# A change to a kernel

A Trainium2 kernel in raw Bass. Each change is traced through the code before it is run; then its result is given, and at the end why.

## The inputs

From the reference program:

~~~python
kernel_name = 'mk_audio_tower_d1_tok_audfeat256_r4_1d9ae4'
~~~

The reference program's inputs, by name, type and shape:

~~~text
x: float32 [64, 64, 375]
L0_tok_w: float32 [1, 64]
L0_tok_b: float32 [1]
L0_attn_Q: float32 [8, 32, 64]
L0_attn_K: float32 [8, 32, 64]
L0_attn_VO: float32 [8, 64, 64]
L0_ffn_W1: float32 [64, 256]
L0_ffn_b1: float32 [256]
L0_ffn_Wg: float32 [256, 8]
L0_ffn_bg: float32 [8]
L0_ffn_Wd: float32 [8, 256, 64]
L0_ffn_bd: float32 [8, 64]
~~~

## The kernel

This version passes the check below.

~~~python
from contextlib import ExitStack
import concourse.bass as bass
from concourse import mybir
F32 = mybir.dt.float32
F32R = mybir.dt.float32r
I32 = mybir.dt.int32
BF16 = mybir.dt.bfloat16
ALU = mybir.AluOpType
ACT = mybir.ActivationFunctionType
AX = mybir.AxisListType
def audio_tower_kernel(nc, x, tok_w, tok_b, Q, K, VO, W1, b1, Wg, bg, Wd, bd, out):
    B, F, T_RAW = x.shape
    WIN = 8
    NW = -(-T_RAW // WIN)
    T = NW * WIN
    H, R, _ = Q.shape
    HID = W1.shape[1]
    E = Wg.shape[1]
    NPAIR = B // 2
    P = 128
    TP = 64
    NQ = 4
    QP = NPAIR // NQ
    NR = QP // 2
    HC = H // 2
    LNW = QP * NW
    NSTEP = NPAIR // 2
    G4 = 4 * NW
    QS = NSTEP // NQ
    NF = 8
    FT = 8 * NW
    HCH = HID // P
    STARTS = [0, P, FT - P]
    SKIP = 2 * P - (FT - P)
    EC = E * F
    EPS = 1e-5
    WARM = 4
    COARSE = -(1 << 12)
    with ExitStack() as ctx:
        def sb(name, shape, dt=F32):
            return ctx.enter_context(nc.sbuf_tensor(name, shape, dt))
        def ps(name, shape):
            return ctx.enter_context(nc.psum_tensor(name, shape, F32))
        def sem(name):
            return ctx.enter_context(nc.semaphore(name))
        x_sb = sb("x_sb", [P, NPAIR, T])
        wcol = sb("wcol", [P, 1])
        eps = sb("eps", [P, 1])
        tokb = sb("tokb", [P, 1])
        wscore = sb("wscore", [P, QP * (96 + 2)])
        sel = sb("sel", [96, QP, P], BF16)
        ident = sb("ident", [P, P])
        mean64 = sb("mean64", [P, P])
        ones3 = sb("ones3", [96, P], BF16)
        wmax = sb("wmax", [96, NW])
        wmaxb = sb("wmaxb", [96, NW])
        wexp = sb("wexp", [96, NQ, T])
        wsum = sb("wsum", [96, NW])
        wrec = sb("wrec", [96, NQ, NW])
        wrest = [sb(f"wrest{s}", [96, T]) for s in range(2)]
        wmid = [sb(f"wmid{s}", [96, T], BF16) for s in range(2)]
        wpieces = sb("wpieces", [96, NQ, T], BF16)
        wbc = sb("wbc", [P, 2, 2, T])
        prod = sb("prod", [P, 2, 2, T])
        hT = sb("hT", [P, NPAIR, NW])
        xnT = sb("xnT", [P, NPAIR, NW])
        xn_coarse = sb("xn_coarse", [P, NPAIR, NW])
        xn_fine = sb("xn_fine", [P, NPAIR, NW])
        cen = sb("cen", [P, LNW])
        sq = sb("sq", [P, LNW])
        rstd = sb("rstd", [P, LNW])
        q_sb = sb("q_sb", [R, H, F])
        k_sb = sb("k_sb", [R, H, 2, F])
        XG = [sb(f"XG{s}", [P, 4, NW], F32R) for s in range(2)]
        mm_coarse = sb("mm_coarse", [P, HC * P], F32R)
        mm_fine = sb("mm_fine", [P, HC * P], F32R)
        VOg = sb("VOg", [P, 4, F])
        XT = [sb(f"XT{s}", [P, 4, P]) for s in range(2)]
        XB = [sb(f"XB{s}", [P, 4, P]) for s in range(2)]
        G = [sb(f"G{s}", [P, HC, G4]) for s in range(2)]
        rmax = sb("rmax", [P, 16])
        D = sb("D", [P, 16, NW])
        Ex = sb("Ex", [P, 16, NW])
        rsum = sb("rsum", [P, 16])
        rrec = [sb(f"rrec{s}", [P, 16]) for s in range(2)]
        Pn = [sb(f"Pn{s}", [P, 16, TP]) for s in range(2)]
        PT = sb("PT", [P, 4, G4])
        C = sb("C", [P, 4, 4, NW])
        w1_sb = sb("w1_sb", [P, HID])
        w1_coarse = sb("w1_coarse", [P, HID], F32R)
        w1_fine = sb("w1_fine", [P, HID], F32R)
        b1_sb = sb("b1_sb", [P, HCH])
        wg_sb = sb("wg_sb", [P, HCH, E])
        bg_sb = sb("bg_sb", [P, E])
        wd_sb = sb("wd_sb", [P, HCH, E, F])
        w_bits = sb("w_bits", [P, HCH * EC], I32)
        w1_bits = sb("w1_bits", [P, HID], I32)
        wd_coarse = sb("wd_coarse", [P, HCH, EC], F32R)
        wd_fine = sb("wd_fine", [P, HCH, EC], F32R)
        bdrow = sb("bdrow", [96, EC])
        bdmid = sb("bdmid", [96, EC], BF16)
        bd3 = sb("bd3", [96, EC], BF16)
        rank = sb("rank", [P, E])
        hq = [sb(f"hq{s}", [F, FT]) for s in range(2)]
        xq = [sb(f"xq{s}", [P, FT], F32R) for s in range(2)]
        Hs = [sb(f"Hs{s}", [P, HCH, FT]) for s in range(2)]
        h_coarse = [sb(f"h_coarse{s}", [P, HCH, FT], F32R) for s in range(2)]
        h_fine = [sb(f"h_fine{s}", [P, HCH, FT], F32R) for s in range(2)]
        lg = sb("lg", [P, 3, E])
        lmax = sb("lmax", [P, 3])
        ld = sb("ld", [P, 3, E])
        le = sb("le", [P, 3, E])
        lsum = sb("lsum", [P, 3])
        lrec = sb("lrec", [P, 3])
        lscore = sb("lscore", [P, 3, E])
        lbest = sb("lbest", [P, 3])
        lmask = sb("lmask", [P, 3, E])
        gate = sb("gate", [P, 3, E])
        z = x_sb[:, :, :].rearrange("p n t -> p (n t)")[:, 0:2 * EC].rearrange("p (s e f) -> p s e f", s=2, e=E)
        ysel = sb("ysel", [P, 3, F])
        osb = [sb(f"osb{s}", [P, 3, F]) for s in range(2)]
        bank = ps("bank", [P, 8, 512])
        psScore = [bank[0:96, i, 0:T] for i in range(NQ)]
        psMM = bank[:, 4, :]
        psW = bank[:, 6:8, 0:T]
        psLN = bank[:, 7, 0:LNW]
        psG = bank[:, 0:2, :]
        psT = bank[:, 0:2, :]
        psS = bank[:, 2:4, :]
        psO = bank[:, 2, 0:2 * NW]
        psC = bank[:, 4:6, :]
        psH = [bank[:, i, 0:FT] for i in (0, 1)]
        psL = [bank[:, i, 0:3 * E] for i in (2, 3)]
        psR = [bank[:, i, 64:64 + 3 * F] for i in (2, 3)]
        psY = [bank[:, i, :] for i in (4, 5, 6)]
        NX = 8
        s_x = [sem(f"s_x{i}") for i in range(NX)]
        s_wload = sem("s_wload")
        s_aload = sem("s_aload")
        s_fload = sem("s_fload")
        s_bdload = sem("s_bdload")
        ALOADS = 16 * (3 + 4)
        FLOADS = 16 * (5 + HCH)
        s_zero = sem("s_zero")
        s_vz = sem("s_vz")
        s_pz = sem("s_pz")
        s_sel = sem("s_sel")
        s_idt = sem("s_idt")
        s_wsc = sem("s_wsc")
        s_rank = sem("s_rank")
        s_warm = sem("s_warm")
        s_score = sem("s_score")
        s_wmax, s_wmaxb, s_wsub, s_wexp, s_wsum, s_wrec, s_wprob = [
            sem(n) for n in ("s_wmax", "s_wmaxb", "s_wsub", "s_wexp", "s_wsum", "s_wrec", "s_wprob")]
        s_wpc = sem("s_wpc")
        s_wpool = sem("s_wpool")
        s_wbc = sem("s_wbc")
        s_wcp = sem("s_wcp")
        s_prod = sem("s_prod")
        s_prodp = sem("s_prodp")
        s_pool = sem("s_pool")
        s_mm = sem("s_mm")
        s_mmc = sem("s_mmc")
        s_mmb = sem("s_mmb")
        s_wbits = sem("s_wbits")
        s_wcoarse = sem("s_wcoarse")
        s_wfine = sem("s_wfine")
        s_mean = sem("s_mean")
        s_cen = sem("s_cen")
        s_sq = sem("s_sq")
        s_var = sem("s_var")
        s_ln = sem("s_ln")
        s_rstd = sem("s_rstd")
        s_nrm = sem("s_nrm")
        s_crs = sem("s_crs")
        s_xn = sem("s_xn")
        s_xt = [sem(f"s_xt{i}") for i in range(2)]
        s_xg = [sem(f"s_xg{i}") for i in range(2)]
        s_g = sem("s_g")
        s_gev = sem("s_gev")
        s_s = sem("s_s")
        s_xtr = sem("s_xtr")
        s_xb = sem("s_xb")
        s_max = sem("s_max")
        s_sub = sem("s_sub")
        s_exp = sem("s_exp")
        s_sum = sem("s_sum")
        s_rec = sem("s_rec")
        s_pn = sem("s_pn")
        s_t = sem("s_t")
        s_pt = sem("s_pt")
        s_c = sem("s_c")
        s_cev = sem("s_cev")
        s_o = sem("s_o")
        s_res = sem("s_res")
        s_bd = sem("s_bd")
        s_xq = [sem(f"s_xq{i}") for i in range(2)]
        s_h = sem("s_h")
        s_gelu = sem("s_gelu")
        s_hc = sem("s_hc")
        s_hf = sem("s_hf")
        s_lg = sem("s_lg")
        s_y = sem("s_y")
        s_lgb, s_lmax, s_lsub, s_gexp, s_lsum, s_lrec, s_lscore, s_lbest, s_lmask, s_gate = [
            sem(n) for n in ("s_lgb", "s_lmax", "s_lsub", "s_gexp", "s_lsum", "s_lrec", "s_lscore", "s_lbest",
                             "s_lmask", "s_gate")]
        s_z = sem("s_z")
        s_ys = sem("s_ys")
        s_fin = sem("s_fin")
        s_out = [sem(f"s_out{i}") for i in range(2)]
        def after(eng, s, v):
            if not isinstance(v, int) or v > 0:
                eng.wait_ge(s, v)
        def steps(eng, first, last, lo, hi, body):
            for k in range(first, lo):
                body(k, k % 2, k // 2)
            if hi > lo:
                assert (hi + 1 - lo) % 2 == 0
                with eng.Fori(0, (hi + 1 - lo) // 2) as i:
                    for s in range(lo, lo + 2):
                        body(i * 2 + s, s % 2, i + s // 2)
            for k in range(max(hi, lo - 1) + 1, last + 1):
                body(k, k % 2, k // 2)
        def attention_steps(eng, step, before_loop=lambda: None):
            step(-2, 0, 1, 5)
            step(-1, 1, 1, 6)
            step(0, 0, 1, 3)
            before_loop()
            with eng.Fori(2, NQ) as q:
                for j in range(QS):
                    step(q * QS + (j + 1 - 2 * QS), (j + 1) % 2, q, j)
            for k in range(2 * QS + 1, NSTEP + 1):
                step(k, k % 2, SECOND_LN.get(k), 4 if k in SECOND_LN else None)
        def link(eng, ins, s, n):
            ins.then_inc(s, 1)
            eng.wait_ge(s, n)
        def split3(eng, src, rest, mid, pieces, s, n):
            link(eng, eng.tensor_copy(pieces, src), s, n + 1)
            link(eng, eng.tensor_tensor(rest, src, pieces, ALU.subtract), s, n + 2)
            link(eng, eng.tensor_copy(mid, rest), s, n + 3)
            link(eng, eng.tensor_copy(pieces[32:64], mid[32:64]), s, n + 4)
            link(eng, eng.tensor_tensor(pieces[64:96], rest[64:96], mid[64:96], ALU.subtract), s, n + 5)
        SECOND_LN = {9: 0, 10: 1, 13: 2}
        LATE_SCALES = {9: (NQ - 1, NQ - 1), 10: (NQ, 0), 11: (NQ + 1, 1), 14: (NQ + 2, 2)}
        def runs(k, n=NSTEP):
            return not isinstance(k, int) or 0 <= k < n
        def at(k, n):
            return slice(k, k + n) if isinstance(k, int) else bass.ds(k, n)
        block = ctx.enter_context(nc.Block())
        @block.sync
        def _(sp):
            xv = x.rearrange("(p b) f t -> (b f) p t", b=2)
            per = NPAIR // NX
            for i in range(NX):
                sp.dma_start(x_sb[:, i * per:(i + 1) * per, 0:T_RAW], xv[:, i * per:(i + 1) * per, :]).then_inc(s_x[i], 16)
            def load_x(k, s):
                after(sp, s_xtr, k - 1)
                for half, src in enumerate((xn_coarse, xn_fine)):
                    dst = XG[s][half * F:half * F + F, :, :].bitcast(F32).rearrange("p (r b) t -> p r b t", b=2)
                    for b2 in range(2):
                        sp.dma_start(dst[:, :, b2, :], src[b2 * F:b2 * F + F, at(k * 2, 2), :]).then_inc(s_xg[s], 16)
                dst = XT[s][:, :, :].rearrange("p (r b) c -> p r b c", b=2)
                for b2 in range(2):
                    for par in range(2):
                        sp.dma_start(dst[par * TP:par * TP + F, :, b2, par * TP:par * TP + NW],
                                     xnT[b2 * F:b2 * F + F, at(k * 2, 2), :]).then_inc(s_xt[s], 16)
            sp.wait_ge(s_zero, 1)
            sp.wait_ge(s_xn, 1)
            for k in range(QS):
                load_x(k, k % 2)
            with sp.Fori(1, NQ) as q:
                sp.wait_ge(s_xn, q + 1)
                for j in range(QS):
                    load_x(q * QS + j, j % 2)
            def load_xq(k, s, h):
                sp.wait_ge(s_xn, h + (NQ + 1))
                after(sp, s_lg, k - 1)
                for to, src in ((xq[s][0:F, :].bitcast(F32), xn_coarse), (xq[s][F:P, :].bitcast(F32), xn_fine),
                                (hq[s][:, :], hT)):
                    dst = to.rearrange("p (r b t) -> p r b t", b=2, t=NW)
                    for b2 in range(2):
                        sp.dma_start(dst[:, :, b2, :], src[b2 * F:b2 * F + F, at(k * 4, 4), :]).then_inc(s_xq[s], 16)
            steps(sp, 0, NF - 1, 2, NF - 1, load_xq)
        @block.gpsimd
        def _(pool):
            pool.memset(ident[:, :], 0.0).then_inc(s_pz, 1)
            pool.memset(sel[:, :, :], 0.0).then_inc(s_pz, 1)
            pool.wait_ge(s_pz, 2)
            pool.affine_select(out=ident[:, :], in_=ident[:, :], compare_op=ALU.not_equal, fill=1.0,
                               base=0, pattern=[[-1, P]], channel_multiplier=1).then_inc(s_idt, 1)
            for j in range(3):
                pool.wait_ge(s_idt if j == 0 else s_sel, max(j, 1))
                v = sel[32 * j:32 * j + 32, :, :].rearrange("q i (b f) -> q i b f", b=2)
                pool.affine_select(out=v, in_=v, compare_op=ALU.not_equal, fill=1.0, base=0,
                                   pattern=[[-2, QP], [-1, 2], [0, F]], channel_multiplier=1).then_inc(s_sel, 1)
            pool.wait_ge(s_sel, 3)
            for s in range(2):
                pool.memset(Pn[s][:, :, :], 0.0).then_inc(s_pz, 1)
            pool.wait_ge(s_pz, 4)
            for e in range(E):
                pool.memset(rank[:, e:e + 1], float(E - e)).then_inc(s_rank, 1)
            def round_products(n, s, direct=0):
                pool.wait_ge(s_wcp, n + 1)
                after(pool, s_pool, n - 1)
                pool.tensor_tensor(prod[:, s, direct:2, :], x_sb[:, at(n * 2 + direct, 2 - direct), :],
                                   wbc[:, s, direct:2, :], ALU.mult).then_inc(s_prodp, 1)
            def normalise(k, s):
                pool.wait_ge(s_rec, k + 1)
                after(pool, s_t, k - 1)
                pool.tensor_tensor(Pn[s][:, :, 0:NW], Ex[:, :, :],
                                   rrec[s][:, :].unsqueeze(2).to_broadcast([P, 16, NW]),
                                   ALU.mult).then_inc(s_pn, 1)
            def step(k, s, q=None, slot=None):
                if slot in (1, 2):
                    round_products(q * NR + 2 * (slot - 1), 0)
                if runs(k + 1):
                    normalise(k + 1, 1 - s)
                if slot in (1, 2):
                    round_products(q * NR + 2 * (slot - 1) + 1, 1)
                if slot in (5, 6):
                    round_products(q * NR + slot - 3, slot - 5)
            for n in range(NR):
                round_products(n, n % 2, direct=1)
            def window_weights(q):
                pool.wait_ge(s_wrec, q + 1)
                v = wexp[:, q, :].rearrange("p (w k) -> p w k", k=WIN)
                n = 6 * (q - 2)
                link(pool, pool.tensor_tensor(v, v, wrec[:, q, :].unsqueeze(2).to_broadcast([96, NW, WIN]), ALU.mult), s_wpool, n + 1)
                split3(pool, wexp[:, q, :], wrest[1][:, :], wmid[1][:, :], wpieces[:, q, :], s_wpool, n + 1)
            def fine_weights():
                pool.wait_ge(s_wbits, 2)
                for f, w, bits in ((w1_fine[:, :], w1_sb[:, :], w1_bits),
                                   (wd_fine[:, :, :].rearrange("p c m -> p (c m)"),
                                    wd_sb[:, :, :, :].rearrange("p c e f -> p (c e f)"), w_bits)):
                    pool.tensor_tensor(f, w, bits[:, :].bitcast(F32), ALU.subtract).then_inc(s_wfine, 1)
            for n in range(2):
                round_products(NR + n, n)
            window_weights(2)
            def before_loop():
                window_weights(3)
                fine_weights()
            attention_steps(pool, step, before_loop)
            pool.wait_ge(s_bdload, 48)
            split3(pool, bdrow[:, :], z[0:96, 0, :, :].rearrange("p e c -> p (e c)"), bdmid[:, :], bd3[:, :], s_bd, 0)
            def fine_hidden(k, s):
                pool.wait_ge(s_hc, k + 1)
                after(pool, s_y, 3 * (k - 1))
                pool.tensor_tensor(h_fine[s][:, :, :], Hs[s][:, :, :], h_coarse[s][:, :, :], ALU.subtract).then_inc(s_hf, 1)
            def store(k, s, _):
                if runs(k + 1, NF):
                    fine_hidden(k + 1, 1 - s)
                pool.wait_ge(s_fin, k + 1)
                o = out.rearrange("b t c -> (b t) c")[at(k * FT, FT), :]
                pool.dma_start(o[0:2 * P, :].rearrange("(j p) c -> p j c", p=P), osb[s][:, 0:2, :]).then_inc(s_out[s], 16)
                pool.dma_start(o[2 * P:FT, :], osb[s][SKIP:P, 2, :]).then_inc(s_out[s], 16)
            fine_hidden(0, 0)
            steps(pool, 0, NF - 1, 1, NF - 2, store)
            for s in range(2):
                pool.wait_ge(s_out[s], 32 * (NF // 2))
        @block.scalar
        def _(act):
            for b2 in range(2):
                act.dma_start(wcol[b2 * F:b2 * F + F, :], tok_w.rearrange("o f -> f o")).then_inc(s_wload, 16)
            act.dma_start(tokb[:, :], tok_b.rearrange("(o a) -> o a", a=1).to_broadcast([P, 1])).then_inc(s_wload, 16)
            act.dma_start(q_sb[:, :, :], Q.rearrange("h r d -> r h d")).then_inc(s_aload, 16)
            for copy in range(2):
                act.dma_start(k_sb[:, :, copy, :], K.rearrange("h r d -> r h d")).then_inc(s_aload, 16)
            vov = VO.rearrange("(cc c2 par) d e -> c2 d cc par e", c2=2, par=2)
            for c2 in range(2):
                for cc in range(2):
                    act.dma_start(VOg[c2 * F:c2 * F + F, 2 * cc:2 * cc + 2, :], vov[c2, :, cc]).then_inc(s_aload, 16)
            for half in range(2):
                act.dma_start(w1_sb[half * F:half * F + F, :], W1).then_inc(s_fload, 16)
            act.dma_start(b1_sb[:, :], b1.rearrange("(c p) -> p c", p=P), allow_slow_non_contiguous=True).then_inc(s_fload, 16)
            act.dma_start(wg_sb[:, :, :], Wg.rearrange("(c p) e -> p c e", p=P)).then_inc(s_fload, 16)
            act.dma_start(bg_sb[:, :], bg.rearrange("(o e) -> o e", o=1).to_broadcast([P, E])).then_inc(s_fload, 16)
            for c in range(HCH):
                act.dma_start(wd_sb[:, c, :, :], Wd[:, c * P:(c + 1) * P, :].rearrange("e p c -> p e c")).then_inc(s_fload, 16)
            act.wait_ge(s_vz, 4)
            for j in range(3):
                act.dma_start(bdrow[32 * j:32 * j + 1, :], bd.rearrange("(o e) c -> o (e c)", o=1)).then_inc(s_bdload, 16)
            act.preload_act_table_set("natural_log_exp_and_others")
            def window_exp(q):
                act.wait_ge(s_wsub, q + 1)
                nc.scalar.activation(wexp[:, q, :], wexp[:, q, :], ACT.Exp).then_inc(s_wexp, 1)
            def copy_weights(n, s, direct=0):
                act.wait_ge(s_wbc, n + 1)
                after(act, s_prodp, n - 1)
                nc.scalar.copy(wbc[:, s, direct:2, :], psW[:, direct:2, :]).then_inc(s_wcp, 1)
            def square(n):
                act.wait_ge(s_cen, n + 1)
                nc.scalar.activation(sq[:, :], cen[:, :], ACT.Square).then_inc(s_sq, 1)
            def inverse_root(n):
                act.wait_ge(s_var, n + 1)
                nc.scalar.activation(sq[:, :], psLN, ACT.Ln, bias=eps[:, 0:1]).then_inc(s_ln, 1)
                act.wait_ge(s_ln, n + 1)
                nc.scalar.activation(rstd[:, :], sq[:, :], ACT.Exp, scale=-0.5).then_inc(s_rstd, 1)
            def evac_g(k, s):
                after(act, s_s, k - 1)
                for a in range(2):
                    act.wait_ge(s_g, k * 2 + (a + 1))
                    nc.scalar.copy(G[s][:, 2 * a:2 * a + 2, :].rearrange("p c n -> p (c n)"), psG[:, a, 0:2 * G4]).then_inc(s_gev, 1)
            def exp(k):
                act.wait_ge(s_sub, k + 1)
                after(act, s_pn, k)
                nc.scalar.activation(Ex[:, :, :], D[:, :, :], ACT.Exp, scale=float(F) ** -0.5).then_inc(s_exp, 1)
            def evac_t(k):
                act.wait_ge(s_t, k + 1)
                after(act, s_c, k)
                nc.scalar.copy(PT[:, :, :].rearrange("p b (g t) -> p (b g) t", t=NW),
                               psT.rearrange("p k (g t) -> p (k g) t", t=TP)[:, :, 0:NW]).then_inc(s_pt, 1)
            def evac_c(k):
                act.wait_ge(s_c, k + 1)
                after(act, s_o, k)
                nc.scalar.copy(C[:, :, :, :].rearrange("p (k b) g t -> p k b (g t)", k=2),
                               psC[:, :, 0:2 * G4].rearrange("p k (b n) -> p k b n", b=2)).then_inc(s_cev, 1)
            def step(k, s, q=None, slot=None):
                ln = q + NQ if slot == 4 else q
                if runs(k + 2):
                    evac_g(k + 2, s)
                if runs(k + 1):
                    exp(k + 1)
                if runs(k):
                    evac_t(k)
                if slot == 1 or slot == 2:
                    copy_weights(q * NR + 2 * (slot - 1), 0)
                if slot == 3 or slot == 4:
                    square(ln)
                if runs(k):
                    evac_c(k)
                if slot == 5 or slot == 6:
                    copy_weights(q * NR + slot - 3, slot - 5)
                if slot == 1 or slot == 2:
                    copy_weights(q * NR + 2 * (slot - 1) + 1, 1)
                if slot == 3 or slot == 4:
                    inverse_root(ln)
            window_exp(0)
            window_exp(1)
            for n in range(NR):
                copy_weights(n, n % 2, direct=1)
            square(0)
            inverse_root(0)
            window_exp(2)
            for n in range(2):
                copy_weights(NR + n, n)
            window_exp(3)
            for n, (c, bits) in enumerate(((w1_coarse[:, :], w1_bits), (wd_coarse[:, :, :].rearrange("p c m -> p (c m)"), w_bits))):
                act.wait_ge(s_wbits, n + 1)
                nc.scalar.copy(c, bits[:, :].bitcast(F32)).then_inc(s_wcoarse, 1)
            attention_steps(act, step)
            square(2 * NQ - 1)
            inverse_root(2 * NQ - 1)
            def gelu(k, s):
                act.wait_ge(s_h, k + 1)
                after(act, s_y, 3 * (k - 1))
                for c in range(HCH):
                    nc.scalar.activation(Hs[s][:, c, :], psH[c], ACT.Gelu, bias=b1_sb[:, c:c + 1]).then_inc(s_gelu, 1)
            def gate_exp(k):
                act.wait_ge(s_lsub, k + 1)
                nc.scalar.activation(le[:, :, :], ld[:, :, :], ACT.Exp).then_inc(s_gexp, 1)
            def coarse_hidden(k, s):
                act.wait_ge(s_gelu, k * 2 + 2)
                after(act, s_y, 3 * (k - 1))
                nc.scalar.copy(h_coarse[s][:, :, :], Hs[s][:, :, :]).then_inc(s_hc, 1)
            act.wait_ge(s_fload, FLOADS)
            act.preload_act_table_set("gelu_and_others")
            gelu(0, 0)
            coarse_hidden(0, 0)
            def fstep(k, s, _):
                act.preload_act_table_set("exp_and_others")
                gate_exp(k)
                if runs(k + 1, NF):
                    act.preload_act_table_set("gelu_and_others")
                    gelu(k + 1, 1 - s)
                    coarse_hidden(k + 1, 1 - s)
            steps(act, 0, NF - 1, 1, NF - 2, fstep)
        @block.vector
        def _(dve):
            def coarse(bits, v):
                return nc.vector.tensor_scalar(bits, v.bitcast(I32), COARSE, None, ALU.bitwise_and)
            nc.vector.memset(prod[:, 0, 0, :], 0.0).then_inc(s_wsc, 1)
            nc.vector.memset(wscore[:, :], 0.0).then_inc(s_wsc, 1)
            nc.vector.memset(x_sb[:, :, T_RAW:T], 0.0).then_inc(s_wsc, 1)
            nc.vector.memset(eps[:, :], EPS).then_inc(s_wsc, 1)
            dve.wait_ge(s_wsc, 4)
            dve.wait_ge(s_wload, 48)
            for b2 in range(2):
                dst = wscore[b2 * F:b2 * F + F, :].rearrange("p (i c) -> p i c", c=98)[:, :, b2:b2 + 65:32]
                nc.vector.tensor_copy(dst, wcol[b2 * F:b2 * F + F, :].unsqueeze(2).to_broadcast([F, QP, 3])).then_inc(s_wsc, 1)
            for v in (XT[0][:, :, :], XT[1][:, :, :]):
                nc.vector.memset(v, 0.0).then_inc(s_vz, 1)
            nc.vector.memset(bdrow[:, :], 0.0).then_inc(s_vz, 1)
            nc.vector.memset(mean64[:, :], 0.0).then_inc(s_vz, 1)
            dve.wait_ge(s_vz, 4)
            for b2 in range(2):
                nc.vector.memset(mean64[b2 * F:b2 * F + F, b2 * F:b2 * F + F], 1.0 / F).then_inc(s_vz, 1)
            dve.wait_ge(s_vz, 6)
            nc.vector.memset(ones3[:, :], 1.0).then_inc(s_zero, 1)
            win = "p (w k) -> p w k"
            def window_max(q):
                n = q + 1
                dve.wait_ge(s_score, n)
                sq_ = psScore[q].rearrange(win, k=WIN)
                link(dve, nc.vector.tensor_reduce(wmax[:, :], sq_, AX.X, ALU.max), s_wmax, n)
                link(dve, nc.vector.tensor_scalar(wmaxb[:, :], wmax[:, :], tokb[0:96, 0:1], None, ALU.add), s_wmaxb, n)
                nc.vector.scalar_tensor_tensor(
                    out=wexp[:, q, :].rearrange(win, k=WIN), in0=sq_, scalar=tokb[0:96, 0:1],
                    in1=wmaxb[:, :].unsqueeze(2).to_broadcast([96, NW, WIN]), op0=ALU.add,
                    op1=ALU.subtract).then_inc(s_wsub, 1)
            def window_sums(q):
                n = q + 1
                dve.wait_ge(s_wexp, n)
                link(dve, nc.vector.tensor_reduce(wsum[:, :], wexp[:, q, :].rearrange(win, k=WIN), AX.X, ALU.add), s_wsum, n)
                link(dve, nc.vector.reciprocal(wrec[:, q, :], wsum[:, :]), s_wrec, n)
            def window_weights(q):
                link(dve, nc.vector.tensor_tensor(wexp[:, q, :].rearrange(win, k=WIN), wexp[:, q, :].rearrange(win, k=WIN),
                                                  wrec[:, q, :].unsqueeze(2).to_broadcast([96, NW, WIN]), ALU.mult), s_wprob, q + 1)
                split3(dve, wexp[:, q, :], wrest[0][:, :], wmid[0][:, :], wpieces[:, q, :], s_wpc, q * 5)
            def direct_product(n, s):
                dve.wait_ge(s_wbc, n + 1)
                after(dve, s_pool, n - 1)
                if n == 0:
                    dve.wait_ge(s_warm, WARM)
                nc.vector.tensor_tensor(prod[:, s, 0, :], x_sb[:, 2 * n, :], psW[:, 0, :], ALU.mult).then_inc(s_prod, 1)
            def pool_round(n, s):
                if isinstance(n, int) and n < NR:
                    dve.wait_ge(s_prod, n + 1)
                dve.wait_ge(s_prodp, n + 1)
                nc.vector.tensor_reduce(hT[:, at(n * 2, 2), :], prod[:, s, :, :].rearrange("p j (w k) -> p j w k", k=WIN),
                                        AX.X, ALU.add).then_inc(s_pool, 1)
            def quarter(t, q):
                return t[:, at(q * QP, QP), :].rearrange("p r t -> p (r t)")
            def centre(n, q):
                dve.wait_ge(s_mean, n + 1)
                nc.vector.tensor_tensor(cen[:, :], quarter(hT, q), psLN, ALU.subtract).then_inc(s_cen, 1)
            def scale(n, q):
                dve.wait_ge(s_rstd, n + 1)
                link(dve, nc.vector.tensor_tensor(quarter(xnT, q), cen[:, :], rstd[:, :], ALU.mult), s_nrm, n + 1)
                link(dve, coarse(quarter(xn_coarse, q).bitcast(I32), quarter(xnT, q)), s_crs, n + 1)
                nc.vector.tensor_tensor(quarter(xn_fine, q), quarter(xnT, q), quarter(xn_coarse, q), ALU.subtract).then_inc(s_xn, 1)
            sS = psS[:, :, 0:2 * G4].rearrange("p k (g u) -> p k g u", u=NW)
            def max_sub(k):
                dve.wait_ge(s_xtr, k + 1)
                link(dve, nc.vector.tensor_reduce(rmax[:, :].rearrange("p (k g) -> p k g", k=2), sS, AX.X, ALU.max), s_max, k + 1)
                after(dve, s_exp, k)
                nc.vector.tensor_tensor(D[:, :, :].rearrange("p (k g) u -> p k g u", k=2), sS,
                                        rmax[:, :].rearrange("p (k g) -> p k g", k=2).unsqueeze(3).to_broadcast([P, 2, 8, NW]),
                                        ALU.subtract).then_inc(s_sub, 1)
            def evac_xb(k, s):
                after(dve, s_c, k - 1)
                nc.vector.tensor_copy(XB[s][:, 0:2, :], psS[:, :, 384:512]).then_inc(s_xb, 1)
                nc.vector.tensor_copy(XB[s][:, 2:4, :], psC[:, :, 384:512]).then_inc(s_xb, 1)
            def row_sum(k, s):
                dve.wait_ge(s_exp, k + 1)
                link(dve, nc.vector.tensor_reduce(rsum[:, :], Ex[:, :, :], AX.X, ALU.add), s_sum, k + 1)
                after(dve, s_pn, k - 1)
                nc.vector.reciprocal(rrec[s][:, :], rsum[:, :]).then_inc(s_rec, 1)
            def residual(k):
                dve.wait_ge(s_o, k + 1)
                h = hT[:, at(k * 2, 2), :].rearrange("p r t -> p (r t)")
                nc.vector.tensor_tensor(h, h, psO, ALU.add).then_inc(s_res, 1)
            def step(k, s, q=None, slot=None):
                ln = q + NQ if slot == 4 else q
                if runs(k + 1):
                    max_sub(k + 1)
                    evac_xb(k + 1, 1 - s)
                if slot == 3:
                    pool_round(q * NR + 3, 1)
                if runs(k + 1):
                    row_sum(k + 1, 1 - s)
                if runs(k - 1):
                    residual(k - 1)
                if slot == 0:
                    scale(q - 1, q - 1)
                if isinstance(k, int) and k in LATE_SCALES:
                    scale(*LATE_SCALES[k])
                if slot == 3 or slot == 4:
                    centre(ln, q)
                if slot == 2:
                    pool_round(q * NR + 1, 1)
                if slot == 5 or slot == 6:
                    pool_round(q * NR + slot - 4, 6 - slot)
                if slot == 1 or slot == 2:
                    pool_round(q * NR + 2 * (slot - 1), 0)
            window_max(0)
            window_sums(0)
            window_weights(0)
            window_max(1)
            window_sums(1)
            direct_product(0, 0)
            direct_product(1, 1)
            pool_round(0, 0)
            direct_product(2, 0)
            pool_round(1, 1)
            direct_product(3, 1)
            pool_round(2, 0)
            pool_round(3, 1)
            dve.wait_ge(s_mm, 1)
            link(dve, coarse(w_bits[:, 0:HC * P], psMM), s_mmb, 1)
            centre(0, 0)
            nc.vector.tensor_copy(mm_coarse[:, :], w_bits[:, 0:HC * P].bitcast(F32)).then_inc(s_mmc, 1)
            nc.vector.tensor_tensor(mm_fine[:, :], psMM, w_bits[:, 0:HC * P].bitcast(F32), ALU.subtract).then_inc(s_mmc, 1)
            window_max(2)
            scale(0, 0)
            window_weights(1)
            window_sums(2)
            window_max(3)
            window_sums(3)
            dve.wait_ge(s_mmc, 2)
            dve.wait_ge(s_fload, FLOADS)
            for bits, w in ((w1_bits, w1_sb[:, :]), (w_bits, wd_sb[:, :, :, :].rearrange("p c e f -> p (c e f)"))):
                coarse(bits[:, :], w).then_inc(s_wbits, 1)
            pool_round(NR, 0)
            attention_steps(dve, step)
            centre(2 * NQ - 1, NQ - 1)
            scale(2 * NQ - 1, NQ - 1)
            dve.wait_ge(s_rank, E)
            rk = rank[:, :].unsqueeze(1).to_broadcast([P, 3, E])
            bgv = bg_sb[:, :].unsqueeze(1).to_broadcast([P, 3, E])
            def wide(v):
                return v.unsqueeze(2).to_broadcast([P, 3, E])
            def fstep(k, s, h):
                n = k + 1
                dve.wait_ge(s_lg, n)
                link(dve, nc.vector.tensor_tensor(lg[:, :, :], psL[s].rearrange("p (j e) -> p j e", e=E), bgv, ALU.add), s_lgb, n)
                link(dve, nc.vector.tensor_reduce(lmax[:, :], lg[:, :, :], AX.X, ALU.max), s_lmax, n)
                link(dve, nc.vector.tensor_tensor(ld[:, :, :], lg[:, :, :], wide(lmax[:, :]), ALU.subtract), s_lsub, n)
                link(dve, nc.vector.scalar_tensor_tensor(out=lscore[:, :, :], in0=ld[:, :, :], scalar=0.0, in1=rk,
                                                    op0=ALU.is_equal, op1=ALU.mult), s_lscore, n)
                link(dve, nc.vector.tensor_reduce(lbest[:, :], lscore[:, :, :], AX.X, ALU.max), s_lbest, n)
                nc.vector.tensor_tensor(lmask[:, :, :], lscore[:, :, :], wide(lbest[:, :]), ALU.is_equal).then_inc(s_lmask, 1)
                dve.wait_ge(s_gexp, n)
                link(dve, nc.vector.tensor_reduce(lsum[:, :], le[:, :, :], AX.X, ALU.add), s_lsum, n)
                link(dve, nc.vector.reciprocal(lrec[:, :], lsum[:, :]), s_lrec, n)
                dve.wait_ge(s_lmask, n)
                link(dve, nc.vector.tensor_tensor(gate[:, :, :], lmask[:, :, :], wide(lrec[:, :]), ALU.mult), s_gate, n)
                for j in range(3):
                    dve.wait_ge(s_y, k * 3 + (j + 1))
                    link(dve, nc.vector.tensor_tensor(z[:, j % 2, :, :], psY[j].rearrange("p (e c) -> p e c", e=E),
                                                 gate[:, j, :].unsqueeze(2).to_broadcast([P, E, F]), ALU.mult),
                         s_z, k * 3 + (j + 1))
                    nc.vector.tensor_reduce(ysel[:, j, :], z[:, j % 2, :, :].rearrange("p e c -> p c e"), AX.X,
                                            ALU.add).then_inc(s_ys, 1)
                dve.wait_ge(s_ys, k * 3 + 3)
                after(dve, s_out[s], h * 32)
                nc.vector.tensor_tensor(osb[s][:, :, :], ysel[:, :, :], psR[s].rearrange("p (j c) -> p j c", j=3),
                                        ALU.add).then_inc(s_fin, 1)
            steps(dve, 0, NF - 1, 2, NF - 1, fstep)
        @block.tensor
        def _(pe):
            mm = nc.tensor.matmul
            def score(q, lo, hi):
                for i in range(lo, hi):
                    pair = q * QP + i
                    if pair % (NPAIR // NX) == 0:
                        pe.wait_ge(s_x[pair // (NPAIR // NX)], 16)
                    last = mm(psScore[q], wscore[:, i * 96:i * 96 + 96], x_sb[:, pair, :], start=(i == 0), stop=(i == QP - 1))
                if hi == QP:
                    last.then_inc(s_score, 1)
            def broadcast(n, q, r):
                if isinstance(n, int):
                    pe.wait_ge(s_wpc, q * 5 + 5)
                after(pe, s_wcp, n)
                after(pe, s_ln, q)
                if isinstance(n, int):
                    after(pe, s_prod, min(n, NR))
                for j in range(2):
                    last = mm(psW[:, j, :], sel[:, 2 * r + j, :], wpieces[:, at(q, 1), :], start=True, stop=True)
                last.then_inc(s_wbc, 1)
            def mean(n, q):
                if n is q:
                    pe.wait_ge(s_pool, q * NR + NR)
                    pe.wait_ge(s_wcp, q * NR + NR)
                else:
                    pe.wait_ge(s_res, (q + 1) * QS)
                    pe.wait_ge(s_ln, n)
                mm(psLN, mean64[:, :], hT[:, at(q * QP, QP), :].rearrange("p r t -> p (r t)"),
                   start=True, stop=True).then_inc(s_mean, 1)
            def variance(n):
                pe.wait_ge(s_sq, n + 1)
                mm(psLN, mean64[:, :], sq[:, :], start=True, stop=True).then_inc(s_var, 1)
            def make_g(k, s):
                pe.wait_ge(s_xg[s], (k - s) * 32 + 64)
                after(pe, s_gev, k * 2)
                after(pe, s_pt, k - 2)
                for c in range(HC):
                    for i, w in enumerate((mm_coarse, mm_fine)):
                        last = mm(psG[:, c // 2, (c % 2) * G4:(c % 2 + 1) * G4], w[:, c * P:(c + 1) * P], XG[s][:, :, :],
                                  start=(i == 0), stop=(i == 1))
                    if c % 2 == 1:
                        last.then_inc(s_g, 1)
            def scores(k, s):
                pe.wait_ge(s_gev, k * 2 + 2)
                pe.wait_ge(s_xt[s], (k - s) * 32 + 64)
                if isinstance(k, int) and k == 0:
                    pe.wait_ge(s_wsub, NQ)
                after(pe, s_sub, k)
                after(pe, s_xb, k * 2)
                after(pe, s_res, k - 2)
                for b in range(4):
                    last = mm(psS[:, b // 2, (b % 2) * G4:(b % 2 + 1) * G4], XT[s][:, b, :],
                              G[s][:, :, b * NW:(b + 1) * NW], start=True, stop=True)
                last.then_inc(s_s, 1)
            def transpose_x(k, s):
                after(pe, s_cev, k - 1)
                for b in range(4):
                    bk = psS if b < 2 else psC
                    last = nc.tensor.transpose(bk[:, b % 2, 384:512], XT[s][:, b, :], ident[:, :])
                last.then_inc(s_xtr, 1)
            def transpose_p(k, s):
                pe.wait_ge(s_pn, k + 1)
                after(pe, s_pt, k)
                for b in range(4):
                    if b % 2 == 0:
                        pe.wait_ge(s_gev, k * 2 + (5 + b // 2) if runs(k + 2) else 2 * NSTEP)
                    for cc in range(2):
                        g = (b % 2) * 2 + cc
                        last = nc.tensor.transpose(psT[:, b // 2, g * P:(g + 1) * P],
                                                   Pn[s][:, b * 4 + 2 * cc:b * 4 + 2 * cc + 2, :].rearrange("p c u -> p (c u)"),
                                                   ident[:, :])
                last.then_inc(s_t, 1)
            def context(k, s):
                pe.wait_ge(s_pt, k + 1)
                pe.wait_ge(s_xb, k * 2 + (4 if runs(k + 1) else 2))
                after(pe, s_cev, k)
                for b in range(4):
                    last = mm(psC[:, b // 2, (b % 2) * G4:(b % 2 + 1) * G4], XB[s][:, b, :], PT[:, b, :],
                              start=True, stop=True)
                last.then_inc(s_c, 1)
            def project(k):
                pe.wait_ge(s_cev, k + 1)
                after(pe, s_res, k)
                pe.wait_ge(s_xb, k * 2 + 5 if runs(k + 2) else 2 * NSTEP)
                for b2 in range(2):
                    for g in range(4):
                        last = mm(psO[b2 * F:b2 * F + F, :], VOg[:, g, :], C[:, :, g, :].rearrange("p (r b) t -> p r b t", b=2)[:, :, b2, :],
                                  start=(g == 0), stop=(g == 3))
                last.then_inc(s_o, 1)
            def step(k, s, q=None, slot=None):
                if runs(k + 1):
                    scores(k + 1, 1 - s)
                if runs(k + 1):
                    transpose_x(k + 1, 1 - s)
                if runs(k + 2):
                    make_g(k + 2, s)
                if slot == 1 or slot == 2:
                    broadcast(q * NR + 2 * (slot - 1), q, 2 * (slot - 1))
                if runs(k):
                    transpose_p(k, s)
                if runs(k - 1):
                    project(k - 1)
                if slot == 3 or slot == 4:
                    mean(q + NQ if slot == 4 else q, q)
                if runs(k):
                    context(k, s)
                if slot == 3 or slot == 4:
                    variance(q + NQ if slot == 4 else q)
                if slot == 1 or slot == 2:
                    broadcast(q * NR + 2 * (slot - 1) + 1, q, 2 * (slot - 1) + 1)
                if slot == 5 or slot == 6:
                    broadcast(q * NR + slot - 3, q, slot - 3)
            pe.wait_ge(s_wsc, 1)
            for _ in range(WARM):
                mm(psC[:, 0, 0:T], prod[:, 0, 0, 0:P], prod[:, 0, 0, :], start=True, stop=True).then_inc(s_warm, 1)
            pe.wait_ge(s_wsc, 6)
            score(0, 0, QP)
            score(1, 0, QP)
            pe.wait_ge(s_sel, 3)
            for r in range(NR):
                broadcast(r, 0, r)
                score(2, 2 * r, 2 * r + 2)
            pe.wait_ge(s_aload, ALOADS)
            for h in range(H):
                last = mm(psMM[:, h * F:(h + 1) * F], k_sb[:, h, :, :].rearrange("r b d -> r (b d)"), q_sb[:, h, :], start=True, stop=True)
            last.then_inc(s_mm, 1)
            pe.wait_ge(s_zero, 1)
            first = 0
            mean(first, first)
            score(3, 0, 3)
            variance(0)
            score(3, 3, QP)
            broadcast(NR, 1, 0)
            broadcast(NR + 1, 1, 1)
            pe.wait_ge(s_mmc, 2)
            pe.wait_ge(s_wsub, 2)
            pe.wait_ge(s_idt, 1)
            attention_steps(pe, step, lambda: pe.wait_ge(s_wpool, 6 * (NQ - 2)))
            mean(2 * NQ - 1, NQ - 1)
            variance(2 * NQ - 1)
            pe.wait_ge(s_wcoarse, 2)
            pe.wait_ge(s_wfine, 2)
            pe.wait_ge(s_bd, 5)
            def hidden(k, s, h):
                pe.wait_ge(s_xq[s], h * 96 + 96)
                after(pe, s_gelu, k * 2)
                for c in range(HCH):
                    for i, w in enumerate((w1_coarse, w1_fine)):
                        last = mm(psH[c], w[:, c * P:(c + 1) * P], xq[s][:, :], start=(i == 0), stop=(i == 1))
                last.then_inc(s_h, 1)
            def gates(k, s):
                pe.wait_ge(s_gelu, k * 2 + 2)
                after(pe, s_fin, k - 1)
                for j, t0 in enumerate(STARTS):
                    for c in range(HCH):
                        mm(psL[s][:, j * E:(j + 1) * E], Hs[s][:, c, t0:t0 + P], wg_sb[:, c, :],
                           start=(c == 0), stop=(c == HCH - 1))
                for j, t0 in enumerate(STARTS):
                    last = nc.tensor.transpose(psR[s][:, j * F:(j + 1) * F], hq[s][:, t0:t0 + P], ident[0:F, 0:F])
                last.then_inc(s_lg, 1)
            def experts(k, s):
                pe.wait_ge(s_hf, k + 1)
                for j, t0 in enumerate(STARTS):
                    after(pe, s_z, k * 3 + (j - 2))
                    for c in range(HCH):
                        for i, (h, w) in enumerate(((h_coarse, wd_coarse), (h_coarse, wd_fine), (h_fine, wd_coarse))):
                            mm(psY[j], h[s][:, c, t0:t0 + P], w[:, c, :], start=(c == 0 and i == 0), stop=False)
                    mm(psY[j], ones3[:, :], bd3[:, :], start=False, stop=True).then_inc(s_y, 1)
            def fstep(k, s, h):
                gates(k, s)
                if runs(k + 1, NF):
                    hidden(k + 1, 1 - s, h + s)
                experts(k, s)
            hidden(0, 0, 0)
            steps(pe, 0, NF - 1, 1, NF - 2, fstep)
_INS = ['x','L0_tok_w','L0_tok_b','L0_attn_Q','L0_attn_K','L0_attn_VO','L0_ffn_W1','L0_ffn_b1','L0_ffn_Wg','L0_ffn_bg','L0_ffn_Wd','L0_ffn_bd']
_OUTS = [((64, 47, 64), 'float32')]
def kernel(**inputs):
    import numpy as _np
    import concourse.bacc as _bacc
    from concourse import mybir as _mybir
    from concourse.bass_utils import run_bass_kernel_spmd as _run
    nc = _bacc.Bacc("TRN2", target_bir_lowering=False, num_devices=1)
    arrays, args = {}, []
    for name in _INS:
        a = _np.ascontiguousarray(inputs[name])
        arrays[f"in_{name}_dram"] = a
        args.append(nc.dram_tensor(f"in_{name}_dram", a.shape, _mybir.dt.from_np(a.dtype), kind="ExternalInput").ap())
    for i, (shape, dtype) in enumerate(_OUTS):
        dt = _mybir.dt.from_np(_np.dtype(dtype))
        args.append(nc.dram_tensor(f"out_{i}_dram", shape, dt, kind="ExternalOutput").ap())
    audio_tower_kernel(nc, *args)
    r = _run(nc, [arrays], core_ids=[0])
    got = tuple(r.results[0][f"out_{i}_dram"] for i in range(len(_OUTS)))
    return got[0]
~~~

## The check

Each version is built for the chip and then run in the instruction-level simulator with its race detector on. The run must end, and the outputs must be finite and agree with the reference within bounds. A version can fail by a data race, a semaphore race, a deadlock, NaN or inf, wrong values, a read of memory that it has not written, or a refusal by the build. The simulator fills memory that was never written with NaN and refuses most reads of bytes that still belong to an earlier tile. The race detector takes semaphore waits and drains, with what follows from them, as order. Queue order serves between TensorE's matmuls and transposes, except in the row-tile case below; on another engine it does not order a compute instruction's write after an earlier compute instruction's read, whatever the distance. It also counts as data races, when nothing orders them, two engines on one PSUM bank and 32-partition quadrant, reads included; two matmuls from different row tiles of one tiling mode into one bank and quadrant; and two Pool instructions in which different Q7 cores both read or both write the same 16 partitions, the cores being counted from each operand's start partition. A wait on an engine's compute instruction covers its earlier compute instructions. Most reads of SBUF or PSUM bytes last written under another tensor's name are refused, padding included.

## Change 1, to the kernel above

~~~diff
--- before.py
+++ after.py
@@ -57,8 +57,8 @@
         wexp = sb("wexp", [96, NQ, T])
         wsum = sb("wsum", [96, NW])
         wrec = sb("wrec", [96, NQ, NW])
-        wrest = [sb(f"wrest{s}", [96, T]) for s in range(2)]
-        wmid = [sb(f"wmid{s}", [96, T], BF16) for s in range(2)]
+        wrest = sb("wrest", [96, T])
+        wmid = sb("wmid", [96, T], BF16)
         wpieces = sb("wpieces", [96, NQ, T], BF16)
         wbc = sb("wbc", [P, 2, 2, T])
         prod = sb("prod", [P, 2, 2, T])
@@ -153,7 +153,6 @@
         s_wmax, s_wmaxb, s_wsub, s_wexp, s_wsum, s_wrec, s_wprob = [
             sem(n) for n in ("s_wmax", "s_wmaxb", "s_wsub", "s_wexp", "s_wsum", "s_wrec", "s_wprob")]
         s_wpc = sem("s_wpc")
-        s_wpool = sem("s_wpool")
         s_wbc = sem("s_wbc")
         s_wcp = sem("s_wcp")
         s_prod = sem("s_prod")
@@ -242,6 +241,8 @@
             link(eng, eng.tensor_tensor(pieces[64:96], rest[64:96], mid[64:96], ALU.subtract), s, n + 5)
         SECOND_LN = {9: 0, 10: 1, 13: 2}
         LATE_SCALES = {9: (NQ - 1, NQ - 1), 10: (NQ, 0), 11: (NQ + 1, 1), 14: (NQ + 2, 2)}
+        BIAS_STEPS = [10, 11, 12, 13, 14]
+        BITS_STEP, COARSE_STEP, FINE_STEP = 12, 14, 15
         def runs(k, n=NSTEP):
             return not isinstance(k, int) or 0 <= k < n
         def at(k, n):
@@ -319,29 +320,36 @@
                     round_products(q * NR + 2 * (slot - 1) + 1, 1)
                 if slot in (5, 6):
                     round_products(q * NR + slot - 3, slot - 5)
-            for n in range(NR):
-                round_products(n, n % 2, direct=1)
-            def window_weights(q):
-                pool.wait_ge(s_wrec, q + 1)
-                v = wexp[:, q, :].rearrange("p (w k) -> p w k", k=WIN)
-                n = 6 * (q - 2)
-                link(pool, pool.tensor_tensor(v, v, wrec[:, q, :].unsqueeze(2).to_broadcast([96, NW, WIN]), ALU.mult), s_wpool, n + 1)
-                split3(pool, wexp[:, q, :], wrest[1][:, :], wmid[1][:, :], wpieces[:, q, :], s_wpool, n + 1)
+                if isinstance(k, int) and k in BIAS_STEPS:
+                    split_bias(BIAS_STEPS.index(k))
+                if isinstance(k, int) and k == FINE_STEP:
+                    fine_weights()
             def fine_weights():
                 pool.wait_ge(s_wbits, 2)
                 for f, w, bits in ((w1_fine[:, :], w1_sb[:, :], w1_bits),
                                    (wd_fine[:, :, :].rearrange("p c m -> p (c m)"),
                                     wd_sb[:, :, :, :].rearrange("p c e f -> p (c e f)"), w_bits)):
                     pool.tensor_tensor(f, w, bits[:, :].bitcast(F32), ALU.subtract).then_inc(s_wfine, 1)
+            def split_bias(i):
+                rest = z[0:96, 0, :, :].rearrange("p e c -> p (e c)")
+                pool.wait_ge(s_bdload, 48)
+                after(pool, s_bd, i)
+                if i == 0:
+                    ins = pool.tensor_copy(bd3[:, :], bdrow[:, :])
+                elif i == 1:
+                    ins = pool.tensor_tensor(rest, bdrow[:, :], bd3[:, :], ALU.subtract)
+                elif i == 2:
+                    ins = pool.tensor_copy(bdmid[:, :], rest)
+                elif i == 3:
+                    ins = pool.tensor_copy(bd3[32:64], bdmid[32:64])
+                else:
+                    ins = pool.tensor_tensor(bd3[64:96], rest[64:96], bdmid[64:96], ALU.subtract)
+                ins.then_inc(s_bd, 1)
+            for n in range(NR):
+                round_products(n, n % 2, direct=1)
             for n in range(2):
                 round_products(NR + n, n)
-            window_weights(2)
-            def before_loop():
-                window_weights(3)
-                fine_weights()
-            attention_steps(pool, step, before_loop)
-            pool.wait_ge(s_bdload, 48)
-            split3(pool, bdrow[:, :], z[0:96, 0, :, :].rearrange("p e c -> p (e c)"), bdmid[:, :], bd3[:, :], s_bd, 0)
+            attention_steps(pool, step)
             def fine_hidden(k, s):
                 pool.wait_ge(s_hc, k + 1)
                 after(pool, s_y, 3 * (k - 1))
@@ -434,6 +442,11 @@
                     copy_weights(q * NR + 2 * (slot - 1) + 1, 1)
                 if slot == 3 or slot == 4:
                     inverse_root(ln)
+                if isinstance(k, int) and k == COARSE_STEP:
+                    for n, (c, bits) in enumerate(((w1_coarse[:, :], w1_bits),
+                                                   (wd_coarse[:, :, :].rearrange("p c m -> p (c m)"), w_bits))):
+                        act.wait_ge(s_wbits, n + 1)
+                        nc.scalar.copy(c, bits[:, :].bitcast(F32)).then_inc(s_wcoarse, 1)
             window_exp(0)
             window_exp(1)
             for n in range(NR):
@@ -444,9 +457,6 @@
             for n in range(2):
                 copy_weights(NR + n, n)
             window_exp(3)
-            for n, (c, bits) in enumerate(((w1_coarse[:, :], w1_bits), (wd_coarse[:, :, :].rearrange("p c m -> p (c m)"), w_bits))):
-                act.wait_ge(s_wbits, n + 1)
-                nc.scalar.copy(c, bits[:, :].bitcast(F32)).then_inc(s_wcoarse, 1)
             attention_steps(act, step)
             square(2 * NQ - 1)
             inverse_root(2 * NQ - 1)
@@ -515,7 +525,7 @@
             def window_weights(q):
                 link(dve, nc.vector.tensor_tensor(wexp[:, q, :].rearrange(win, k=WIN), wexp[:, q, :].rearrange(win, k=WIN),
                                                   wrec[:, q, :].unsqueeze(2).to_broadcast([96, NW, WIN]), ALU.mult), s_wprob, q + 1)
-                split3(dve, wexp[:, q, :], wrest[0][:, :], wmid[0][:, :], wpieces[:, q, :], s_wpc, q * 5)
+                split3(dve, wexp[:, q, :], wrest[:, :], wmid[:, :], wpieces[:, q, :], s_wpc, q * 5)
             def direct_product(n, s):
                 dve.wait_ge(s_wbc, n + 1)
                 after(dve, s_pool, n - 1)
@@ -576,6 +586,11 @@
                     scale(*LATE_SCALES[k])
                 if slot == 3 or slot == 4:
                     centre(ln, q)
+                if isinstance(k, int) and k == BITS_STEP:
+                    dve.wait_ge(s_mmc, 2)
+                    dve.wait_ge(s_fload, FLOADS)
+                    for bits, w in ((w1_bits, w1_sb[:, :]), (w_bits, wd_sb[:, :, :, :].rearrange("p c e f -> p (c e f)"))):
+                        coarse(bits[:, :], w).then_inc(s_wbits, 1)
                 if slot == 2:
                     pool_round(q * NR + 1, 1)
                 if slot == 5 or slot == 6:
@@ -603,15 +618,14 @@
             window_max(2)
             scale(0, 0)
             window_weights(1)
+            window_max(3)
             window_sums(2)
-            window_max(3)
-            window_sums(3)
-            dve.wait_ge(s_mmc, 2)
-            dve.wait_ge(s_fload, FLOADS)
-            for bits, w in ((w1_bits, w1_sb[:, :]), (w_bits, wd_sb[:, :, :, :].rearrange("p c e f -> p (c e f)"))):
-                coarse(bits[:, :], w).then_inc(s_wbits, 1)
+            window_weights(2)
             pool_round(NR, 0)
-            attention_steps(dve, step)
+            def before_loop():
+                window_sums(3)
+                window_weights(3)
+            attention_steps(dve, step, before_loop)
             centre(2 * NQ - 1, NQ - 1)
             scale(2 * NQ - 1, NQ - 1)
             dve.wait_ge(s_rank, E)
@@ -658,8 +672,7 @@
                 if hi == QP:
                     last.then_inc(s_score, 1)
             def broadcast(n, q, r):
-                if isinstance(n, int):
-                    pe.wait_ge(s_wpc, q * 5 + 5)
+                pe.wait_ge(s_wpc, q * 5 + 5)
                 after(pe, s_wcp, n)
                 after(pe, s_ln, q)
                 if isinstance(n, int):
@@ -784,7 +797,7 @@
             pe.wait_ge(s_mmc, 2)
             pe.wait_ge(s_wsub, 2)
             pe.wait_ge(s_idt, 1)
-            attention_steps(pe, step, lambda: pe.wait_ge(s_wpool, 6 * (NQ - 2)))
+            attention_steps(pe, step)
             mean(2 * NQ - 1, NQ - 1)
             variance(2 * NQ - 1)
             pe.wait_ge(s_wcoarse, 2)
~~~

### Trace

1. Hunks in order.
- `wrest`, `wmid` become single tensors.
- `s_wpool` removed.
- New constants: `BIAS_STEPS` 10..14, `BITS_STEP` 12, `COARSE_STEP` 14, `FINE_STEP` 15.
- Pool: `window_weights(2)`, `(3)` removed; bias split becomes `split_bias(i)` in steps 10..14 (`bd3`, `bdmid`, `z`, `s_bd`); `fine_weights` moves to step 15 (`s_wbits`, `s_wfine`).
- ACT: copies into `w1_coarse`, `wd_coarse` move to step 14 (`s_wcoarse`).
- DVE: `window_weights` uses the single `wrest`, `wmid`; `coarse` into `w1_bits`, `w_bits` moves to step 12; prologue reordered, `window_weights(2)` added, `window_sums(3)` and `window_weights(3)` in `before_loop`.
- PE: `broadcast` always waits `s_wpc >= 5q+5`; the `s_wpool` wait goes.

2. Numbers. The output (64, 47, 64) gives B=64, NW=47, F=64, T=376, NPAIR=32, QP=8, NR=4, NSTEP=16, QS=4. Static steps are -2, -1, 0. The loop q=2,3 gives k=1..8 as register values, slot j=0..3. Static steps 9..16 follow. Steps 10..15 are Python ints, so each moved block is emitted once.

3. `split_bias` writes `rest = z[0:96, 0]`, the first EC columns of `x_sb`, so the leading pairs, now at step 11. Is `x_sb` still read then?
- Pool readers: `round_products(n)` for n=0..3 and 4,5 in the prologue, 6,7 in steps -2,-1, 8..11 at q=2 (k=2,3), 12..15 at q=3 (k=6,7). All are before step 9.
- On Pool the same-engine write after read needs a wait or an explicit drain. `round_products(15)` has `after(pool, s_pool, 14)`; `pool_round(13)` waited `s_prodp >= 14`. That orders Pool's reads of pairs 0..27 before step 11. DVE reads in `direct_product` (pairs 0, 2, 4, 6) precede `pool_round(13)`, and that wait covers them.
- Rounds 14, 15: DVE `pool_round(15)` sits in slot 3 at k=8, before `row_sum(9)`; Pool `normalise(9)` waits `s_rec >= 10`. Covered as well.
- PE `score` reads: DVE `window_max(3)` waits `s_score >= 4`, ahead of any `s_rec`.
The bytes belong to the tensor `x_sb` under both views, so no name changes. The question closes at `pool.wait_ge(s_rec, k + 1)`.

4. The chain inside `split_bias`: i=0 waits `s_bdload >= 48`, i=1..4 wait `s_bd >= i`, the same five instructions and slices as `split3`. `s_bd` ends at 5, matching `pe.wait_ge(s_bd, 5)`. Neighbours are `normalise` instructions, on `Ex`, `rrec`, `Pn`, which share nothing with it. Slices `[32:64]` and `[64:96]` start at the same partition for every operand of one instruction, but the cores are counted from that start. Could i=3 or i=4 meet an unordered Pool instruction on the same partitions with other cores? Step 13 issues `normalise(14)` and then `bd3[32:64]`, step 14 issues `normalise(15)` and then `bd3[64:96]`.

5. That point in detail. The check names "two Pool instructions in which different Q7 cores both read or both write the same 16 partitions". At step 13, `normalise(14)` writes `Pn` on partitions 32..47 with core 2; the next instruction, `pool.tensor_copy(bd3[32:64], bdmid[32:64])`, writes partitions 32..47 with core 0 by that count. Its waits are `s_bdload >= 48` and `s_bd >= 3`. `s_bd` reached 3 from i=2 in step 12, issued before `normalise(14)`, so that wait covers only instructions up to i=2. Nothing orders `normalise(14)` with i=3. In the passing code `split3` runs `link` after every instruction: the first full-range copy is waited on, which covers all earlier Pool work, and each offset instruction is waited on before the next one. The offset instructions therefore never had an unordered neighbour. Now they do. After i=3, `normalise(15)` waits `s_rec >= 16` and `s_t >= 14`; neither depends on `s_bd` 4, and i=4 waits `s_bd >= 4`, which does not cover `normalise(15)`. The rule as worded speaks of partitions, not of tensors or bytes; whether different tensors are exempt is not stated. The Trainium skill, page "GPSIMD Engine Reference", states that consecutive Pool instructions are no barrier between cores and that each core starts the next instruction when its own share ends. By the wording of the check, `normalise(14)` and i=3 both read and both write partitions 32..63 through different cores with no order: a data race.

6. DVE window weights. `s_wprob` goes to q+1 and `s_wpc` to 5q+5 in order q=0,1,2,3; the `link` waits match. Each `split3` ends in a waited instruction, so reuse of `wrest`, `wmid` is ordered. `window_weights(3)` follows `window_sums(3)`, which waits `s_wexp >= 4` and links `s_wrec`. The DVE offset instructions fall under no core rule.

7. Reordered `window_max(3)` before `window_sums(2)`. It writes `wmax` and `wmaxb`, the latter last read by the unlinked `scalar_tensor_tensor` of `window_max(2)`; the links in `scale(0, 0)` and `window_weights(1)` cover that read. It waits `s_score >= 4`; PE reaches `score(3, 3, QP)` after `variance(0)`, which needs `centre(0, 0)`, already issued. ACT `window_exp(2)` needs `s_wsub >= 3` only. `window_exp(3)` comes after `copy_weights(4), (5)`, needing `broadcast(4), (5)` and `s_wpc >= 10`, given by `window_weights(1)`. No cycle.

8. `broadcast` in the loop waits `s_wpc >= 15` for q=2 and 20 for q=3. DVE reaches 20 in `before_loop`, after its step 0, which depends on PE steps up to 0 and on no broadcast of q=2. PE does not wait on it until k=2. This replaces the `s_wpool` wait and orders the reads of `wpieces[:, q]`. PSUM bank 3, read by `window_max(3)`, is still guarded by `pe.wait_ge(s_wsub, NQ)` in `scores(0)`.

9. Weight bits. Step 12 on DVE waits `s_mmc >= 2` before overwriting `w_bits` and `s_fload >= FLOADS`. ACT step 14 waits `s_wbits` 1 and 2, Pool step 15 waits 2; DVE step 12 needs only work of ACT and Pool steps up to 12. PE waits `s_wcoarse >= 2` and `s_wfine >= 2` before `hidden`. `fine_weights` uses all 128 partitions from 0, like its neighbours. Ordered, without deadlock.

10. DVE's later writes of `z` in `fstep` wait `s_y`, which follows PE's `s_bd >= 5`, so Pool's reads of `rest` are done. SBUF use shrinks.

11. Weighing. Counts, waits and aliasing of `z` all close. The one open item is step 5: the offset Pool instructions i=3 and i=4 lose the `link` fencing and sit beside `normalise(14)` and `normalise(15)` with no order. The detector goes by waits, so the finding holds on every schedule, first at step 13. It fails to fire only if the rule is limited to shared bytes, since the tensors differ. The expected outcome is a reported data race on the Pool engine.

Verdict before the run: it fails with a data race (chance of passing: 30 in 100).

### Result

The version failed with a data race.

~~~text
RaceCondition: Serialization hazard (Pool instruction with Q7 core 2 reading SBUF partitions 32-47 then Pool instruction with Q7 core 0 reading SBUF partitions 32-47): the earlier instruction is Pool instruction #55 and engine Pool is only synchronized with Pool instructions through #54 when the current instruction issues; two Q7 cores both reading, or both writing, the same 16 SBUF partitions at the same time can corrupt data and hang the Pool engine (seen on trn2 hardware). Make the Pool engine wait for the earlier instruction's completion before it issues the current one.
Earlier instruction:
I-498 :  PL TensorTensor wait:S[s_t]>=13 out=[dt.float32@Pn0_set:[[1024, 128], [64, 16], [1, 47]]] in=[dt.float32@Ex_set:[[752, 128], [1, 752]], dt.float32@rrec0_set:[[16, 128], [1, 16], [0, 47]]] op=AluOpType.mult  update:S[s_pn]++1
Current instruction:
I-501 :  PL TensorCopy wait:S[s_bd]>=3 out=[dt.bfloat16@bd3_set+16384:[[512, 32], [1, 512]]] in=[dt.bfloat16@bdmid_set+16384:[[512, 32], [1, 512]]]  update:S[s_bd]++1
~~~

## Trying a fix

Step 5 found this fault: #55 (I-498) is `normalise(14)`, core 2 on partitions 32-47; I-501 is i=3, core 0, whose `s_bd` wait reaches only #54. A repair must fence i=3 and i=4 on both sides, `normalise(15)` and `fine_weights` being the next neighbours.

~~~diff
--- before.py
+++ after.py
@@ -335,4 +335,6 @@
                 pool.wait_ge(s_bdload, 48)
                 after(pool, s_bd, i)
+                if i > 2:
+                    pool.wait_ge(s_pn, BIAS_STEPS[i] + 2)
                 if i == 0:
                     ins = pool.tensor_copy(bd3[:, :], bdrow[:, :])
@@ -346,4 +348,6 @@
                     ins = pool.tensor_tensor(bd3[64:96], rest[64:96], bdmid[64:96], ALU.subtract)
                 ins.then_inc(s_bd, 1)
+                if i > 2:
+                    pool.wait_ge(s_bd, i + 1)
             for n in range(NR):
                 round_products(n, n % 2, direct=1)
~~~

`normalise(14)` and `normalise(15)` raise `s_pn` to 15 and 16, the counts awaited before i=3 and i=4. The waits on `s_bd` 4 and 5 then hold back `normalise(15)` and `fine_weights`. All four counts come from Pool instructions already issued, so no cycle arises. The remaining risk is a second fault in the moved weight work or the reordered DVE prologue; the trace's ordering arguments there recount soundly. Chance of passing: 88 in 100.

The patched version passed the check.

The pass confirms that waits around i=3 and i=4 suffice in the simulator; the patched version was not run on a chip. The patch cures the fault and leaves i=0 to i=2 free. It gives up the overlap of these two instructions with their Pool neighbours. The trailing waits could instead stand before `normalise(15)` and `fine_weights`; no run tested any of the added waits alone. The try is wrong that the trace's ordering arguments for the moved weight work all recount soundly: the one of step 9 on `fine_weights` does not hold, as the hindsight shows.

## Why change 1 failed

The rule is the check's: different Q7 cores that both read, or both write, the same 16 partitions need a wait or an explicit drain between the two Pool instructions, even on different tensors. Before the change `split3` protected these lines, its `link` waiting on every instruction. Such overlap can corrupt data and hang Pool on trn2.

The trace in hindsight. Step 5 decided it. Step 9 is false where it calls `fine_weights` like its neighbours and ordered: step 15 issues no `normalise`, so the Pool instruction before it is i=4, which starts at partition 64, and `s_wbits >= 2` does not cover i=4. Step 4, which names only `normalise` as neighbours, and step 11, which leaves one open item, miss the same pair. The failing run stopped before reaching it, and the wait for `s_bd` 5 after i=4 in the patched version closes it. The result settles the doubt of steps 5 and 11: different tensors are not exempt, since the earlier instruction reads `Ex` and `rrec0` while the current one reads `bdmid`. The message reports the read pair. The further unordered pairs of step 5, `normalise(15)` against i=3 and i=4, were not reached; the patched version closes them with the waits for `s_bd` 4 and `s_pn` 16.

To carry over. When Pool compute instructions are moved among others, count the Q7 cores from each operand's start partition. Where two instructions both read, or both write, the same 16 partitions through different cores, check that waits order the later after the earlier, whichever tensors they touch.
